# A change to a kernel

A Trainium2 kernel in raw Bass. Each change is traced through the code before it is run; then its result is given, and at the end why.

## The inputs

From the reference program:

~~~python
kernel_name = 'mk_xattn_ffn_d2_seqx_r8_cf6c20'
~~~

The reference program's inputs, by name, type and shape:

~~~text
x: float32 [2, 512, 128]
ctx_1024: float32 [2, 77, 128]
L0_xattn_Wqkv: float32 [384, 128]
L0_xattn_Wout: float32 [128, 128]
L0_xattn_b_out: float32 [128]
L0_xattn_Wgate: float32 [128, 128]
L0_xattn_b_gate: float32 [128]
L0_xattn_gamma: float32 [128]
L0_xattn_beta: float32 [128]
L0_ffn_Wg: float32 [128, 8]
L0_ffn_bg: float32 [8]
L0_ffn_W1: float32 [8, 128, 512]
L0_ffn_b1: float32 [8, 512]
L0_ffn_W2: float32 [8, 512, 128]
L0_ffn_b2: float32 [8, 128]
L1_xattn_W_Q: float32 [128, 128]
L1_xattn_b_Q: float32 [128]
L1_xattn_W_K: float32 [128, 128]
L1_xattn_b_K: float32 [128]
L1_xattn_W_V: float32 [128, 128]
L1_xattn_b_V: float32 [128]
L1_xattn_W_O: float32 [128, 128]
L1_xattn_b_O: float32 [128]
L1_ffn_router_w: float32 [8, 128]
L1_ffn_w1: float32 [8, 128, 512]
L1_ffn_w2: float32 [8, 512, 128]
~~~

## The kernel

This version passes the check below. Parts that the changes do not touch are left out, as marked.

~~~python
import numpy as np
import concourse.bass as bass
from concourse import mybir
from contextlib import ExitStack
B, T, D = 2, 512, 128
KV = 77
H, DH = 16, 8
P = 128
TILES = B * T // P
TB = T // P
KP = KV + 1
Q4 = 4
BN = 128
NEAR = P * BN // T + 2
LOW = 64
ST = 3 * H // Q4 * DH
GT = 2
GROUPS = TILES // GT
GQ = GT * P
UG = H // Q4
UNITS = UG * GROUPS
AHEAD = 2
# ... lines 23 to 25 left out
FC = FF // P
SLOT = 384
SC = SLOT // P
# ... lines 29 to 32 left out
NPAIR = B * T * K2
ROW = D + 1
CAP_D = int(1.25 * B * T * K2 / E) + 1
# ... lines 36 to 42 left out
C_COS, C_SIN, C_MASK = 0, T, 2 * T
# ... lines 44 to 47 left out
C_END = C_BCOL + TB * P
R_BOUT, R_BGATE, R_BO, R_BV, R_BG, R_B2 = 0, D, 2 * D, 3 * D, 4 * D, 4 * D + E
R_END = R_B2 + E * D
V_GAMMA, V_BETA, V_BOUT, V_BQ, V_BK, V_B1 = 0, 1, 2, 3, 4, 5
# ... lines 52 to 66 stand in the diff
               (0, "queries", 3), (1, "stack", 2), (2, "stack", 3)],
              [(-1, "tokens", 0), (-1, "queries", 0), (-1, "tokens", 1), (-1, "tokens", 2), (-1, "queries", 1),
               (-1, "stack", 0), (-1, "tokens", 3), (-1, "queries", 2), (-1, "stack", 1), (0, "queries", 3),
# ... lines 70 to 76 left out
DVE_QUERIES = [[(-1, "rotated", 0), (-1, "keys", 0), (-1, "rotated", 1), (-1, "stack", 0), (-1, "rotated", 2),
                (-1, "bias", 0), (-1, "stack", 1), (0, "rotated", 3), (1, "stack", 2), (1, "stack", 3),
                (3, "keys", 1)],
               [(-1, "sum", 0), (-1, "sum", 1), (-1, "norm", 0), (-1, "sum", 2), (-1, "norm", 1),
# ... lines 81 to 86 stand in the diff
def due(steps, u):
    for name, delay in steps.items():
        g, rest = divmod(u - delay - (UG - 1), UG)
# ... lines 90 to 92 left out
        elif rest == 0 and 0 <= g < GROUPS and not (g == GROUPS - 1 and name + "3" in steps):
            yield name, g
def bias_factors():
    pos = np.arange(BN, dtype=np.float64)
    dist = np.abs(pos[None, :] - pos[:, None])
    bias = np.exp(-dist * 0.1) - dist * 0.05
# ... lines 99 to 103 left out
    over_keys = bias @ weights(KV)
    over_tokens = weights(T)
    for t in range(TB):
        first = min(max(t * P * BN // T - 1, 0), BN - NEAR)
        yield over_keys[first:first + NEAR], over_tokens[first:first + NEAR, t * P:(t + 1) * P]
def constants():
# ... lines 110 to 112 left out
    freqs = np.arange(T, dtype=np.float32)[:, None] * inv_freq.astype(np.float32)[None, :]
    lane = np.arange(P) % DH
    angle = freqs[:, lane % half].T.astype(np.float32)
    c[:, C_COS:C_COS + T] = np.cos(angle.astype(np.float64))
    c[:, C_SIN:C_SIN + T] = np.where(lane[:, None] < half, -1.0, 1.0) * np.sin(angle.astype(np.float64))
    for t, (by_key, by_token) in enumerate(bias_factors()):
        for first in (0, LOW):
# ... lines 120 to 122 left out
    own = np.where(part < ST, part // DH % Q4, part - ST)
    c[:, C_MASK:C_MASK + Q4] = own == np.arange(Q4)[None, :]
    c[:, C_IOTA:C_IOTA + E] = np.arange(E)[None, :]
# ... lines 126 to 132 stand in the diff
    ACT = mybir.ActivationFunctionType
    AX = mybir.AxisListType
    with ExitStack() as stack:
        def sb(name, shape, dt=F32):
            return stack.enter_context(nc.sbuf_tensor(name, shape, dt))
        def sem(name):
            return stack.enter_context(nc.semaphore(name))
        sent = [nc.dram_tensor(f"sent{m}", (NSLOT, ROW), F32, kind="Internal").ap() for m in range(2)]
        back = [nc.dram_tensor(f"back{m}", (NPAIR, D), F32, kind="Internal").ap() for m in range(2)]
        cst = sb("cst", [P, C_END])
        sqw = sb("sqw", [P, len(W_NAMES), D])
        col = sb("col", [P, V_END])
        row = sb("row", [P, R_END])
# ... lines 146 to 160 left out
        norm = sb("norm", [P, TILES, D])
# ... lines 162 to 167 left out
        inT = sb("inT", [P, B, T])
# ... lines 169 to 171 left out
        qhi = sb("qhi", [P, 2, GQ], F32R)
        qlo = sb("qlo", [P, 2, GQ], F32R)
# ... lines 174 to 179 left out
        qst = sb("qst", [P, UG, B * T], F32R)
# ... lines 181 to 187 left out
        spare = sb("spare", [1, 4])
        one = sb("one", [1, P])
# ... lines 190 to 196 stand in the diff
        top = sb("top", [P, TILES, 8])
        topi = sb("topi", [P, TILES, 8], U32)
# ... lines 199 to 209 left out
        wtok = sb("wtok", [P, TILES, K2])
        xe = sb("xe", [P, E, SC, ROW])
# ... lines 212 to 217 stand in the diff
        raw = hT[:].rearrange("p a f s -> p (a f s)").rearrange("p (n e f) -> p n e f", e=PIECE, f=FF)
        most = sb("most", [P, 1])
        mostu = sb("mostu", [P, 1], U32)
        wover = sb("wover", [P, TILES, E])
        overh = hT[:].rearrange("p a f s -> p (a f s)")[:, 0:FC * T].rearrange("p (f t) -> p f t", f=FC)
        ps = stack.enter_context(nc.psum_tensor("ps", [P, 8, 512], F32))
        BS, BK, BNUM, BDEN, BY, BR = 0, 2, 4, 5, 6, 7
        STACK_BANKS = [BS, BK, BY, BNUM]
        def tokens_bank(g):
            return (BR, BNUM)[g % 2]
        def queries_bank(g):
            return (BY, BDEN)[g % 2]
        def weight(name):
            return sqw[:, W_NAMES.index(name), :]
# ... lines 232 to 234 left out
        s_cst = sem("constants_loaded")
        s_cstb = sem("bias_factors_loaded")
        s_h = sem("first_norm")
        s_rows = sem("row_loads")
# ... lines 239 to 264 left out
        s_qrep = sem("q_stacked")
        s_qstA = sem("q_stack_half_ACT")
        s_qstD = sem("q_stack_half_DVE")
# ... lines 268 to 277 left out
        s_bhigh = sem("bias_factors_high")
        s_bfac = sem("bias_factors")
# ... lines 280 to 289 stand in the diff
        s_base = sem("base_ready")
        s_pair = [sem(f"pair_numbers{m}") for m in range(2)]
# ... lines 292 to 294 left out
        s_log = [sem(f"logits{m}") for m in range(2)]
# ... lines 296 to 298 left out
        s_rank = [sem(f"ranks{m}") for m in range(2)]
        s_slot = [sem(f"slots{m}") for m in range(2)]
# ... lines 301 to 328 left out
        def overflows(eng):
            eng.wait_ge(s_most, 1)
            return eng.If(eng.value_load(mostu[0:1, 0:1], min_val=0, max_val=B * T) > SLOT)
        block = stack.enter_context(nc.Block())
        @block.sync
        def _(sp):
            xt = x.rearrange("b (t p) d -> p (b t) d", p=P)
            sp.dma_start(ctxs[:], ctx.rearrange("b k d -> k b d")).then_inc(s_ctx, 16)
            for b in range(B):
                sp.dma_start(xres[:, TB * b:TB * b + TB, :], xt[:, TB * b:TB * b + TB, :]).then_inc(s_x[b], 16)
            square = sq.rearrange("p (n d) -> p n d", d=D)
            sp.dma_start(sqw[:, 0:W_FIRST, :], square[:, 0:W_FIRST, :]).then_inc(s_sq, 16)
            sp.dma_start(sqw[:, W_FIRST:, :], square[:, W_FIRST:, :]).then_inc(s_rows, 16)
# ... lines 342 to 347 stand in the diff
                                 blank[:]).then_inc(s_blank[m], 16)
                for n in range(TILES):
                    sp.dma_start(back[m][n * GQ:(n + 1) * GQ, :].rearrange("(c p) d -> p c d", p=P),
                                 blank[:, 0:K2, 0:D]).then_inc(s_blank[m], 16)
            def first_weights(m, k):
                if k >= RAWS:
                    sp.wait_ge(s_w1lo[m], k - RAWS + 1)
                w = (w1b, w1d)[m].rearrange("p (n e f) -> p n e f", e=PIECE, f=FF)
                sp.dma_start(raw[:, k % RAWS], w[:, k]).then_inc(s_w1[k], 16)
            sp.wait_ge(s_set, 2)
# ... lines 358 to 360 left out
            sp.dma_start(w2[:], w2b.rearrange("p (e c d) -> p e c d", e=E, c=FC)).then_inc(s_w2[0], 16)
# ... lines 362 to 364 left out
            for m in range(2):
                sp.wait_ge(s_sent[m], 16 * NPAIR // P)
                for e in range(E):
                    if m == 1:
                        sp.wait_ge(s_pair[0], e + 1)
                        sp.wait_ge(s_xT[0], e + 1)
                    sp.dma_start(xe[:, e, :, :], sent[m][e * SLOT:(e + 1) * SLOT, :]
                                 .rearrange("(c p) d -> p c d", p=P)).then_inc(s_xe[e], 16)
                sp.wait_ge(s_back[m], 16 * E * SC)
                for g in range(GROUPS):
                    if m == 1:
                        sp.wait_ge(s_sum[0], GT * (g + 1))
                    sp.dma_start(got[:, GT * g:GT * g + GT, :, :],
                                 back[m][g * GQ * K2:(g + 1) * GQ * K2, :].rearrange("(t p k) d -> p t k d", p=P, k=K2))\
                      .then_inc(s_got[g], 16)
                if m == 0:
                    sp.wait_ge(s_down[0], E)
                    sp.wait_ge(s_sum[0], 1)
                    for k in range(RAWS):
                        first_weights(1, k)
                    sp.dma_start(w2[:], w2d.rearrange("p (e c d) -> p e c d", e=E, c=FC)).then_inc(s_w2[1], 16)
# ... lines 386 to 388 left out
            for g in range(GROUPS):
                sp.wait_ge(s_sum[1], GT * (g + 1))
                sp.dma_start(ot[:, GT * g:GT * g + GT, :], xres[:, GT * g:GT * g + GT, :]).then_inc(s_out, 16)
            sp.wait_ge(s_out, 16 * GROUPS)
        @block.gpsimd
        def _(pool):
# ... lines 395 to 400 left out
            pool.memset(one[:], 1.0).then_inc(s_iset, 1)
# ... lines 402 to 408 left out
            def link(ins):
                step[0] += 1
                ins.then_inc(s_pool, 1)
                pool.wait_ge(s_pool, step[0])
# ... lines 413 to 423 left out
            def send(m, g):
# ... lines 425 to 433 left out
            def residual(g):
                pool.wait_ge(s_hid[1], g + 1)
                pool.tensor_tensor(base[:, of_group(g), :], xres[:, of_group(g), :], hidk[:, of_group(g), 0, 0:D],
                                   ALU.add).then_inc(s_base, 1)
# ... lines 438 to 442 left out
            def route(m):
                for u in range(UNITS + max(POOL_STEPS[m].values())):
                    if u in WEIGHT_TURNS[m]:
                        low_weights(m, WEIGHT_TURNS[m].index(u))
                    for name, g in due(POOL_STEPS[m], u):
                        if name == "deviation":
                            deviations(of_group(g))
                        elif name == "residual":
                            if m == 1:
                                residual(g)
                        else:
                            send(m, g)
            def give_back(m):
                for e in range(E):
# ... lines 457 to 459 left out
                    pool.tensor_copy(pairu[:, e, :], xe[:, e, :, D]).then_inc(s_pair[m], 1)
# ... lines 461 to 468 left out
            def rotary_sum(g):
                pool.wait_ge(s_rope, g + 1)
                q = q32[:, g % 2, :]
                pool.tensor_tensor(q, q, ropeb[:, g % 2, :], ALU.add).then_inc(s_qsum, 1)
            def low_queries(g):
                pool.wait_ge(s_qhi, g + 1)
                if g >= 2:
                    pool.wait_ge(s_qrep, g - 1)
                pool.tensor_tensor(qlo[:, g % 2, :], q32[:, g % 2, :], qhi[:, g % 2, :].bitcast(F32), ALU.subtract)\
# ... lines 478 to 491 left out
            for b in range(B):
                deviations(of_batch(b))
# ... lines 494 to 500 stand in the diff
                pool.tensor_tensor(base[:, s, :], xres[:, s, :], hid[:, s, :], ALU.add).then_inc(s_hbase, 1)
                pool.tensor_tensor(hidb[:, s, :], hid[:, s, :],
                                   row[:, R_BOUT:R_BOUT + D].unsqueeze(1).broadcast_to([P, TB, D]),
                                   ALU.subtract).then_inc(s_hbase, 1)
            pool.tensor_copy(hidk[:, :, :, D], cst[:, C_PAIR:C_PAIR + TILES * K2].rearrange("p (t k) -> p t k", k=K2))\
# ... lines 506 to 515 left out
        def _(act):
            act.dma_start(col[:], cols).then_inc(s_cst, 16)
            act.dma_start(cst[:, 0:C_BROW], consts[:, 0:C_BROW]).then_inc(s_cst, 16)
            act.dma_start(cst[:, C_BROW:C_END], consts[:, C_BROW:C_END]).then_inc(s_cstb, 16)
            act.wait_ge(s_cst, 32)
            for b in range(B):
                own = cst[ST:ST + Q4, C_MASK:C_MASK + Q4].unsqueeze(1).unsqueeze(3).broadcast_to([Q4, UG, Q4, KP])
                act.activation(kst[ST:ST + Q4, b].rearrange("p (j q) k -> p j q k", j=UG), own, ACT.Identity)\
# ... lines 524 to 527 left out
            def load_table(func, n):
                act.activation(spare[0:1, n:n + 1], one[0:1, 0:1], func)
# ... lines 530 to 533 left out
            def attention(a, u):
                if u == 0:
                    maxima(a, 0)
                g, rest = divmod(u - AHEAD - 1, UG)
# ... lines 538 to 545 left out
                        act.wait_ge(s_pv[a], u - RING + 1)
                    act.activation(probT[0:KV, u % RING].rearrange("p (i q) t -> p i (q t)", i=2),
                                   ps[0:KV, BK:BK + 2, :], ACT.Exp).then_inc(s_exp[a], 1)
# ... lines 549 to 560 stand in the diff
                act.copy(hidk[:, s, 1, 0:D], hidk[:, s, 0, 0:D]).then_inc(s_hidk[m], 1)
            def turned(m, g):
                act.wait_ge(s_hTp[m], g + 1)
                b, at = divmod(g, GROUPS // B)
                act.copy(inT[:, b, GQ * at:GQ * at + GQ], ps[:, BR, 0:GQ]).then_inc(s_hTsb[m], 1)
# ... lines 566 to 572 stand in the diff
                    for f in range(FC):
                        n = FC * e + f
# ... lines 575 to 577 left out
                        bias = col[:, V_B1 + n:V_B1 + n + 1] if m == 0 else 0.0
                        act.activation(hT[:, e % 2, f, 0:CAP[m]], ps[:, 2 + n % 4, 0:CAP[m]], ACT.Silu,
                                       bias=bias).then_inc(s_silu[m], 1)
# ... lines 581 to 584 left out
            def attention_input(a, g):
# ... lines 586 to 588 left out
                if a == 0:
                    act.activation(dst, ps[:, tokens_bank(g), 0:GQ], ACT.Identity, scale=col[:, V_GAMMA:V_GAMMA + 1],
                                   bias=col[:, V_BETA:V_BETA + 1]).then_inc(s_inT, 1)
                else:
                    act.copy(dst, ps[:, tokens_bank(g), 0:GQ]).then_inc(s_inT, 1)
            def high_queries(a, g):
                if g >= 2:
                    act.wait_ge(s_qrep, GROUPS * a + g - 1)
                if a == 0:
                    act.wait_ge(s_qsum, g + 1)
                    act.copy(qhi[:, g % 2, :], q32[:, g % 2, :]).then_inc(s_qhi, 1)
                else:
                    act.wait_ge(s_q, GROUPS + g + 1)
                    act.activation(qhi[:, g % 2, :], ps[:, queries_bank(g), 0:GQ], ACT.Identity,
                                   bias=col[:, V_BQ:V_BQ + 1]).then_inc(s_qhi, 1)
            def stack_half(a, g):
                act.wait_ge(s_qrep, GROUPS * a + g + 1)
                act.copy(*stacked(g, 0)).then_inc(s_qstA, 1)
            def query_steps(a, turn):
                for name, g in at_turn(ACT_QUERIES[a], turn):
# ... lines 609 to 616 left out
            for a in range(2):
                query_steps(a, -1)
                load_table(ACT.Exp, 2 + a)
                for u in range(UNITS + max(ACT_STEPS[a].values())):
# ... lines 621 to 624 left out
                    for name, g in due(ACT_STEPS[a], u):
                        steps[name](a, g)
# ... lines 627 to 631 left out
                if a == 0:
                    with overflows(act):
                        for e in range(E):
                            for b in range(B):
                                n = B * e + b
                                for f in range(FC):
# ... lines 638 to 640 left out
                                    act.activation(overh[:, f, :], ps[:, f, :], ACT.Silu,
                                                   bias=col[:, V_B1 + FC * e + f:V_B1 + FC * e + f + 1])\
                                       .then_inc(s_osilu, 1)
        @block.vector
        def _(dve):
            order = {s_dve: 0, s_oorder: 0}
            def link(ins, on=s_dve):
                order[on] += 1
                ins.then_inc(on, 1)
                dve.wait_ge(on, order[on])
            def variances(src, n, at, parts=P):
                for k in range(n):
                    last = dve.bn_stats(stats[0:parts, at + k, :], src[:, k, :])
                link(last)
# ... lines 655 to 658 left out
            def normed(dst, src, n, at, parts=P):
                group[0] += 1
                dve.wait_ge(s_rstd, group[0])
                for k in range(n):
                    last = dve.tensor_scalar(dst[:, k, :], src[:, k, :], mv[0:parts, at + k, 0:1],
                                             rstd[0:parts, at + k:at + k + 1], ALU.subtract, ALU.mult)
# ... lines 665 to 670 left out
            def rows_of(g):
                return slice(GT * g, GT * g + GT)
            def attended(a, g):
                dve.wait_ge(s_nd[a], g + 1)
                b, at = divmod(g, GROUPS // B)
                link(dve.reciprocal(rden, numden[:, 1]))
# ... lines 677 to 687 stand in the diff
                if a == 0:
                    dve.wait_ge(s_tanh, g + 1)
                    dve.wait_ge(s_yread, g + 1)
                    link(dve.scalar_tensor_tensor(out=ytok[:, s, :], in0=norm[:, s, :], scalar=1.0, in1=ytok[:, s, :],
                                                  op0=ALU.add, op1=ALU.mult))
                    link(dve.scalar_tensor_tensor(out=xres[:, s, :], in0=ytok[:, s, :], scalar=0.5, in1=base[:, s, :],
                                                  op0=ALU.mult, op1=ALU.add))
                else:
                    dve.wait_ge(s_yz, GROUPS + g + 1)
                    bo = row[:, R_BO:R_BO + D].unsqueeze(1).broadcast_to([P, GT, D])
                    dve.tensor_tensor(ytok[:, s, :], ps[:, BY, 0:GQ].rearrange("p (t d) -> p t d", t=GT), bo, ALU.add)\
                       .then_inc(s_yread, 1)
                    dve.wait_ge(s_yread, GROUPS + g + 1)
                    link(dve.tensor_tensor(xres[:, s, :], xres[:, s, :], ytok[:, s, :], ALU.add))
                variances(xres[:, s, :], GT, GT * g)
            def hidden(m, g):
                if m == 1 and g == 0:
                    dve.wait_ge(s_sent[0], 16 * NPAIR // P)
                normed(hidk[:, rows_of(g), 0, 0:D], xres[:, rows_of(g), :], GT, GT * g).then_inc(s_hid[m], 1)
            def choose(m, g):
                s = rows_of(g)
                dve.wait_ge(s_log[m], g + 1)
                lp = ps[:, BR, 0:GT * E].rearrange("p (t e) -> p t e", t=GT)
                if m == 0:
                    bg = gbias[:].unsqueeze(1).broadcast_to([P, GT, E])
                    link(dve.scalar_tensor_tensor(out=logit[:, s, :], in0=lp, scalar=GATE_DIV, in1=bg,
                                                  op0=ALU.mult, op1=ALU.add))
                else:
                    link(dve.tensor_copy(logit[:, s, :], lp))
                for t in range(GT * g, GT * g + GT):
                    last = dve.max(top[:, t, :], logit[:, t, :])
                link(last)
# ... lines 720 to 723 left out
                dve.tensor_tensor(wdif[:, s], top[:, s, 1], top[:, s, 0], ALU.subtract).then_inc(s_dif[m], 1)
                dve.wait_ge(s_dve, order[s_dve])
                link(dve.tensor_copy(topf[:, s, :], topi[:, s, 0:K2]))
                iota = cst[:, C_IOTA:C_IOTA + E].unsqueeze(1).unsqueeze(1).broadcast_to([P, GT, K2, E])
                link(dve.tensor_tensor(pick[:, s], topf[:, s, :].unsqueeze(3).broadcast_to([P, GT, K2, E]), iota,
                                       ALU.is_equal))
                dve.tensor_tensor(picked[:, s, :], pick[:, s, 0, :], pick[:, s, 1, :], ALU.add).then_inc(s_pick[m], 1)
            def slots(m, g):
                s = rows_of(g)
                dve.wait_ge(s_rank[m], g + 1)
                rp = ps[:, BR, P:P + GT * E].rearrange("p (t e) -> p t e", t=GT)
                link(dve.tensor_tensor(ranked[:, s], pick[:, s], rp.unsqueeze(2).broadcast_to([P, GT, K2, E]), ALU.mult))
                link(dve.tensor_reduce(rank[:, s, :], ranked[:, s], AX.X, ALU.add))
                dve.tensor_scalar(over[:, s, :], rank[:, s, :], float(CAP[m]), float(NSLOT), ALU.is_ge, ALU.mult)
                link(dve.scalar_tensor_tensor(out=slot[:, s, :], in0=topf[:, s, :], scalar=float(SLOT),
                                              in1=rank[:, s, :], op0=ALU.mult, op1=ALU.add))
                dve.tensor_tensor(slotu[:, s, :], slot[:, s, :], over[:, s, :], ALU.add).then_inc(s_slot[m], 1)
# ... lines 741 to 743 left out
            def keys_and_values(a):
# ... lines 745 to 758 left out
                dve.tensor_tensor(klo[:], kT[:], khi[:].bitcast(F32), ALU.subtract).then_inc(s_ksplit, 1)
# ... lines 760 to 777 left out
            def next_context(m, g):
# ... lines 779 to 781 left out
            def next_parts(m, g):
                if g == GROUPS - 1:
                    keys_and_values(1)
            def next_keys(m, g):
# ... lines 786 to 788 left out
            steps = dict(attended=attended, projected=projected, residual=residual, hidden=hidden,
                         choose=choose, slots=slots, next_context=next_context, next_parts=next_parts,
                         next_keys=next_keys)
# ... lines 792 to 799 left out
            def low_queries(g):
                dve.wait_ge(s_qhi, GROUPS + g + 1)
                if g >= 2:
                    dve.wait_ge(s_qrep, GROUPS + g - 1)
# ... lines 804 to 806 left out
            def stack_half(a, g):
                dve.wait_ge(s_qrep, GROUPS * a + g + 1)
                dve.tensor_copy(*stacked(g, 1)).then_inc(s_qstD, 1)
            def experts(m):
                def rows(e):
# ... lines 812 to 844 left out
            def combine(m, g):
# ... lines 846 to 854 left out
                for t in tiles:
                    dve.scalar_tensor_tensor(out=xres[:, t, :], in0=got[:, t, 1, :], scalar=wtok[:, t, 1:2],
                                             in1=norm[:, t, :], op0=ALU.mult, op1=ALU.add).then_inc(s_sum[m], 1)
            def before_attention(g):
                combine(0, g)
                dve.wait_ge(s_sum[0], GT * (g + 1))
                variances(xres[:, rows_of(g), :], GT, GT * g)
            def attention_norm(g):
                normed(norm[:, rows_of(g), :], xres[:, rows_of(g), :], GT, GT * g).then_inc(s_norm, 1)
            def bias_parts():
                dve.wait_ge(s_cstb, 16)
                by_key = cst[:, C_BROW:C_BROW + TB * KP].rearrange("p (t k) -> p t k", t=TB)
                dve.tensor_copy(btok[:], cst[:, C_BCOL:C_BCOL + TB * P].rearrange("p (t k) -> p t k", t=TB)).then_inc(s_bfac, 1)
                dve.tensor_copy(bkey[:], by_key).then_inc(s_bhigh, 1)
                dve.wait_ge(s_bhigh, 1)
                dve.tensor_tensor(bkey[LOW:P], by_key[LOW:P], bkey[LOW:P].bitcast(F32), ALU.subtract).then_inc(s_bfac, 1)
# ... lines 871 to 882 left out
            dve.wait_ge(s_cst, 32)
            dve.wait_ge(s_ctxT, 1)
            dve.tensor_scalar(kinT[:], ps[:, 0, 0:B * KV].rearrange("p (b k) -> p b k", b=B),
                              col[:, V_GAMMA:V_GAMMA + 1], col[:, V_BETA:V_BETA + 1], ALU.mult, ALU.add)\
               .then_inc(s_kin, 1)
            for b in range(B):
                s = slice(TB * b, TB * b + TB)
                normed(norm[:, s, :], hid[:, s, :], TB, TB * b).then_inc(s_norm, 1)
                if b == 0:
                    keys_and_values(0)
            def query_steps(a, turn):
                for name, g in at_turn(DVE_QUERIES[a], turn):
                    if name == "sum":
                        before_attention(g)
                    elif name == "norm":
# ... lines 898 to 904 left out
                    elif name == "keys":
                        stack_keys(0, g)
# ... lines 907 to 916 stand in the diff
            experts(0)
            with overflows(dve):
                link(dve.tensor_tensor(ranked[:], pick[:], over[:].unsqueeze(3).broadcast_to([P, TILES, K2, E]),
                                       ALU.mult), s_oorder)
                link(dve.tensor_tensor(ranked[:], ranked[:], wtok[:].unsqueeze(3).broadcast_to([P, TILES, K2, E]),
                                       ALU.mult), s_oorder)
                link(dve.tensor_tensor(wover[:], ranked[:, :, 0, :], ranked[:, :, 1, :], ALU.add), s_oorder)
                link(dve.tensor_scalar(wover[:], wover[:], 1.0 / NSLOT, None, ALU.mult), s_oorder)
                for e in range(E):
                    b2 = row[:, R_B2 + e * D:R_B2 + (e + 1) * D].unsqueeze(1).broadcast_to([P, TB, D])
                    for b in range(B):
                        dve.wait_ge(s_odown, B * e + b + 1)
                        y = ytok[:, 0:TB, :]
                        dve.tensor_tensor(y, ps[:, 4, :].rearrange("p (t d) -> p t d", t=TB), b2, ALU.add)\
                           .then_inc(s_osum, 1)
                        dve.wait_ge(s_osum, B * e + b + 1)
                        for k in range(TB):
                            t = TB * b + k
                            last = dve.scalar_tensor_tensor(out=xres[:, t, :], in0=y[:, k, :], scalar=wover[:, t, e:e + 1],
                                                            in1=xres[:, t, :], op0=ALU.mult, op1=ALU.add)
                        link(last, s_oorder)
            query_steps(1, -1)
            for u in range(UNITS + max(DVE_STEPS[1].values())):
                attention(1, u)
                query_steps(1, u)
                for name, g in due(DVE_STEPS[1], u):
                    steps[name](1, g)
# ... lines 944 to 947 left out
        def _(pe):
            def warm_up(n, bank=BR):
# ... lines 950 to 956 left out
            def scores(a, u):
                b, at, j = place(u)
                if j == 0:
                    pe.wait_ge(s_qstA, GROUPS * a + u // UG + 1)
                    pe.wait_ge(s_qstD, GROUPS * a + u // UG + 1)
# ... lines 962 to 976 left out
            def shifted_scores(a, u):
                b, at, j = place(u)
                pe.wait_ge(s_pkTsb[a], u + 1)
                if u == 0:
                    pe.wait_ge(s_qstA, GROUPS * a + 2)
                    pe.wait_ge(s_qstD, GROUPS * a + 2)
# ... lines 983 to 986 left out
                for q in range(Q4):
# ... lines 988 to 990 left out
                    for i in range(GT if a == 0 else 0):
                        t = (at // P + i) % TB
                        o = GQ * (q % 2) + i * P
                        last = pe.matmul(ps[0:KP, BK + q // 2, o:o + P], bkey[0:LOW + NEAR, t, :],
                                         btok[0:LOW + NEAR, t, :], start=False, stop=(i == GT - 1))
                last.then_inc(s_st[a], 1)
            def attend(a, u):
                b, at, j = place(u)
                pe.wait_ge(s_exp[a], u + 1)
                if u == 0:
                    pe.wait_ge(s_qstA, GROUPS * (a + 1))
                    pe.wait_ge(s_qstD, GROUPS * (a + 1))
# ... lines 1003 to 1009 left out
                                         start=(j == 0), stop=(j == UG - 1))
                last.then_inc(s_pv[a], 1)
# ... lines 1012 to 1035 stand in the diff
                    pe.wait_ge(s_slot[m], g)
                if m == 1 and g == 0:
                    pe.wait_ge(s_inT, 2 * GROUPS)
                transposed(BR, lambda k: hidk[:, GT * g + k, 0, 0:D], GT).then_inc(s_hTp[m], 1)
            def logits(m, g):
                pe.wait_ge(s_hTsb[m], g + 1)
                b, at = divmod(g, GROUPS // B)
                for k in range(GT):
                    q0 = GQ * at + k * P
                    last = pe.matmul(ps[:, BR, k * E:(k + 1) * E], inT[:, b, q0:q0 + P], router[:, m, :],
                                     start=True, stop=True)
                last.then_inc(s_log[m], 1)
            def ranks(m, g):
                pe.wait_ge(s_pick[m], g + 1)
                for k in range(GT):
                    t = GT * g + k
                    for s in range(t + 1):
                        last = pe.matmul(ps[:, BR, P + k * E:P + (k + 1) * E], tri[:] if s == t else ones[:],
                                         picked[:, s, :], start=(s == 0), stop=(s == t))
                if m == 0 and g == GROUPS - 1:
                    for t in range(TILES):
                        last = pe.matmul(ps[:, BR, 2 * P:2 * P + E], ones[:], picked[:, t, :],
                                         start=(t == 0), stop=(t == TILES - 1))
                last.then_inc(s_rank[m], 1)
            def project_kv(a):
                pe.wait_ge(s_kin, a + 1)
                names = (("k0", 0), ("k0p", 256)) if a == 0 else (("k1", 0),)
                for name, at in names:
                    pe.matmul(ps[:, 2, at:at + B * KV], weight(name), kinT[:].rearrange("p b k -> p (b k)"),
                              start=True, stop=True)
                for b in range(B):
                    last = pe.matmul(ps[0:KV, 3, b * D:(b + 1) * D], kinT[:, b, :], weight(f"v{a}"),
# ... lines 1068 to 1078 left out
            def next_context(m, g):
# ... lines 1080 to 1082 left out
            def next_parts(m, g):
                if g == GROUPS - 1:
                    pe.wait_ge(s_exp[0], UNITS)
                    project_kv(1)
            def next_keys(m, g):
# ... lines 1088 to 1095 stand in the diff
                    pe.wait_ge(s_kvfree, 1)
                for j in range(UG):
                    for i, part in enumerate((qhi, qlo)):
                        last = pe.matmul(ps[0:ST, STACK_BANKS[g] + j // 2, GQ * (j % 2):GQ * (j % 2) + GQ], sel[:, i, j, :],
                                         part[:, g % 2, :], start=(i == 0), stop=(i == 1))
                last.then_inc(s_qrep, 1)
            def tokens_in(a, g):
# ... lines 1103 to 1107 left out
                transposed(tokens_bank(g), lambda k: norm[:, GT * g + k, :], GT).then_inc(s_inTp, 1)
            def project_q(a, g):
# ... lines 1110 to 1114 left out
                last = pe.matmul(ps[:, queries_bank(g), 0:GQ], weight(f"q{a}"), q, start=True, stop=True)
                if a == 0:
                    last = pe.matmul(ps[:, queries_bank(g), GQ:2 * GQ], weight("q0p"), q, start=True, stop=True)
                last.then_inc(s_q, 1)
            def query_steps(a, turn):
                for name, g in at_turn(PE_QUERIES[a], turn):
# ... lines 1121 to 1128 left out
            def attention(a):
                query_steps(a, -1)
                scores(a, 0)
                query_steps(a, 0)
                maxima(a, 0)
# ... lines 1134 to 1139 stand in the diff
                    if u + 1 < UNITS:
                        maxima(a, u + 1)
                    if u + 2 < UNITS:
                        scores(a, u + 2)
                    if AHEAD <= u < UNITS + AHEAD:
                        attend(a, u - AHEAD)
                    if u >= UNITS + AHEAD:
                        warm_up(WARM_TAIL[a], 1)
                    for name, g in due(PE_STEPS[a], u):
                        steps[name](a, g)
            def experts(m):
# ... lines 1151 to 1157 left out
                def rows_in(e):
# ... lines 1159 to 1161 left out
                    for c in range(SC):
                        n = chunk_rows(EVEN[m], c)
                        last = pe.matmul(ps[:, e % 2, c * P:c * P + n], xe[0:n, e, c, 0:D], ident[0:n, 0:n],
# ... lines 1165 to 1201 left out
            pe.wait_ge(s_sq, 16)
            project_kv(0)
# ... lines 1204 to 1210 stand in the diff
            with overflows(pe):
                for e in range(E):
# ... lines 1213 to 1237 left out
def kernel(x, ctx_1024, L0_xattn_Wqkv, L0_xattn_Wout, L0_xattn_b_out, L0_xattn_Wgate, L0_xattn_b_gate,
           L0_xattn_gamma, L0_xattn_beta, L0_ffn_Wg, L0_ffn_bg, L0_ffn_W1, L0_ffn_b1, L0_ffn_W2, L0_ffn_b2,
           L1_xattn_W_Q, L1_xattn_b_Q, L1_xattn_W_K, L1_xattn_b_K, L1_xattn_W_V, L1_xattn_b_V,
           L1_xattn_W_O, L1_xattn_b_O, L1_ffn_router_w, L1_ffn_w1, L1_ffn_w2):
# ... lines 1242 to 1245 left out
    wq, wk, wv = wqkv[:D].T, wqkv[D:2 * D].T, wqkv[2 * D:].T
    square = [grouped(wq), grouped(partner(wq)), grouped(wk), grouped(partner(wk)), wv, a["L0_xattn_Wout"].T, a["L0_xattn_Wgate"].T,
              grouped(a["L1_xattn_W_Q"]), grouped(a["L1_xattn_W_K"]), a["L1_xattn_W_V"], a["L1_xattn_W_O"]]
    b1 = a["L0_ffn_b1"].reshape(E * FC, P).T
    cols = [a["L0_xattn_gamma"][:, None], a["L0_xattn_beta"][:, None], a["L0_xattn_b_out"][:, None],
            grouped(a["L1_xattn_b_Q"][None, :]).T, grouped(a["L1_xattn_b_K"][None, :]).T, b1]
    rows = [a["L0_xattn_b_out"], a["L0_xattn_b_gate"], a["L1_xattn_b_O"], a["L1_xattn_b_V"], a["L0_ffn_bg"],
# ... lines 1253 to 1255 left out
    def down(w):
        return w.reshape(E, FC, P, D).transpose(2, 0, 1, 3).reshape(P, E * FC * D)
# ... lines 1258 to 1264 stand in the diff
    arrays = {k: np.ascontiguousarray(v) for k, v in arrays.items()}
    nc = bacc.Bacc("TRN2", target_bir_lowering=False, num_devices=1)
    args = [nc.dram_tensor(k, v.shape, mybir.dt.from_np(v.dtype), kind="ExternalInput").ap() for k, v in arrays.items()]
    out = nc.dram_tensor("out", (B, T, D), mybir.dt.float32, kind="ExternalOutput").ap()
    two_block_kernel(nc, *args, out)
    r = run_bass_kernel_spmd(nc, [arrays], core_ids=[0])
    return r.results[0]["out"]
~~~

## The check

Each version is built for the chip and then run in the instruction-level simulator with its race detector on. The run must end, and the outputs must be finite and agree with the reference within bounds. A version can fail by a data race, a semaphore race, a deadlock, NaN or inf, wrong values, a read of memory that it has not written, or a refusal by the build. The simulator fills memory that was never written with NaN and refuses most reads of bytes that still belong to an earlier tile.

## Change 1, to the kernel above

~~~diff
--- before.py
+++ after.py
@@ -52,15 +52,15 @@
 V_END = V_B1 + E * FC
 W_FIRST = 5
 W_NAMES = ["q0", "q0p", "k0", "k0p", "v0", "out0", "gate0", "q1", "k1", "v1", "o1"]
-PE_STEPS = [dict(gate3=5, project=4, gate=7, turn=9, logits=10, ranks=11, next_context=8, next_parts=10,
-                 next_keys=11, turn3=7, logits3=9, ranks3=10),
+PE_STEPS = [dict(project=4, turn=8, logits=9, ranks=10, next_context=8, next_parts=10, next_keys=11,
+                 turn3=6, logits3=8, ranks3=9),
             dict(project=4, turn=7, logits=7, ranks=9)]
-DVE_STEPS = [dict(attended=5, projected3=6, residual3=7, hidden3=9, projected=8, residual=9, hidden=10,
-                  choose=12, slots=13, next_context=11, next_parts=13, next_keys=14, choose3=11, slots3=12),
+DVE_STEPS = [dict(attended=5, projected3=6, residual3=6, hidden3=8, projected=7, residual=7, hidden=9,
+                  choose=11, slots=12, next_context=12, next_parts=13, next_keys=14, choose3=10, slots3=11),
              dict(attended=5, residual=7, hidden=8, choose=10, slots=11)]
-ACT_STEPS = [dict(projected3=4, tanh3=5, projected=5, tanh=7, copies=8, turned=9),
+ACT_STEPS = [dict(tanh3=4, tanh=5, copies=8, turned=8),
              dict(copies=9, turned=7)]
-POOL_STEPS = [dict(deviation=10, residual=12, send=15),
+POOL_STEPS = [dict(deviation=9, residual=12, send=14),
               dict(deviation=5, residual=7, send=10)]
 PE_QUERIES = [[(-1, "tokens", 0), (-1, "queries", 0), (-1, "keys", 0), (-1, "tokens", 1), (-1, "tokens", 2),
                (-1, "queries", 1), (-1, "stack", 0), (-1, "queries", 2), (-1, "tokens", 3), (-1, "stack", 1),
@@ -81,6 +81,7 @@
                 (-1, "sum", 3), (-1, "norm", 2), (-1, "norm", 3), (-1, "low", 0), (-1, "low", 1),
                 (-1, "stack", 0), (-1, "low", 2), (-1, "stack", 1), (0, "low", 3), (1, "stack", 2),
                 (2, "stack", 3)]]
+GATE_TURN = 4
 WEIGHT_TURNS = [[6, 7, 8, 9], [3, 4, 5, 6]]
 def at_turn(queries, turn):
     return [(name, g) for when, name, g in queries if when == turn]
@@ -126,7 +127,7 @@
     token = np.arange(TILES)[None, :, None] * P + np.arange(P)[:, None, None]
     c[:, C_PAIR:C_PAIR + TILES * K2] = (token * K2 + np.arange(K2)).reshape(P, TILES * K2)
     return c
-def two_block_kernel(nc, x, ctx, consts, sq, cols, rows, wg, wr, w1b, w2b, w1d, w2d, out):
+def two_block_kernel(nc, x, ctx, consts, sq, cols, rows, wg, wr, wo, w1b, w2b, w1d, w2d, out):
     F32, BF16, U32 = mybir.dt.float32, mybir.dt.bfloat16, mybir.dt.uint32
     F32R = mybir.dt.float32r
     ALU = mybir.AluOpType
@@ -190,7 +191,6 @@
         attT = sb("attT", [P, B, T])
         numden = cst[:, 0:2 * GQ].rearrange("p (i t) -> p i t", i=2)
         rden = cst[:, 2 * GQ:3 * GQ]
-        yT = cst[:, 3 * GQ:4 * GQ]
         ytok = hidb
         gbias = sb("gbias", [P, E])
         logit = sb("logit", [P, TILES, E])
@@ -212,6 +212,10 @@
         xhi = sb("xhi", [P, 2, SLOT], F32R)
         xlo = sb("xlo", [P, 2, SLOT], F32R)
         hT = sb("hT", [P, 2, FC, SLOT])
+        outer = attT[:, 1, P:2 * P]
+        gatef = xe[0:1, 0, 0, 0:D]
+        gater = qhi[0:LOW + 1, 0, :]
+        gateo = qlo[0:LOW + 1, 0, 0:D]
         ye = probT[:].rearrange("p g h q -> p (g h q)")[:, 0:E * SC * D].rearrange("p (e c d) -> p e c d", e=E, c=SC)
         got = xe[:].rearrange("p e c d -> p (e c d)")[:, 0:TILES * K2 * D]\
             .rearrange("p (t k d) -> p t k d", t=TILES, k=K2)
@@ -280,10 +284,10 @@
         s_pv = [sem(f"attended{m}") for m in range(2)]
         s_nd = [sem(f"attended_in_sbuf{m}") for m in range(2)]
         s_att = [sem(f"attT_ready{m}") for m in range(2)]
-        s_yT = sem("yT_in_sbuf")
+        s_gatep = sem("gate_weights_projected")
+        s_gate = sem("gate_weights_folded")
         s_yz = sem("y_projected")
         s_yread = sem("y_read")
-        s_z = sem("gate_projected")
         s_tanh = sem("gate_tanh")
         s_hbase = sem("residual_ready")
         s_hidk = [sem(f"moe_rows{m}") for m in range(2)]
@@ -342,6 +346,7 @@
             sp.dma_start(row[:], rows.broadcast_to([P, R_END])).then_inc(s_rows, 16)
             sp.dma_start(router[:, 0, :], wg).then_inc(s_rows, 16)
             sp.dma_start(router[:, 1, :], wr).then_inc(s_rows, 16)
+            sp.dma_start(outer, wo).then_inc(s_rows, 16)
             def blanks(m):
                 for e in range(E):
                     sp.dma_start(sent[m][e * SLOT:(e + 1) * SLOT, :].rearrange("(c p) d -> p c d", p=P),
@@ -494,7 +499,7 @@
             for g in range(GROUPS):
                 rotary_sum(g)
                 low_queries(g)
-            pool.wait_ge(s_rows, 64)
+            pool.wait_ge(s_rows, 80)
             pool.wait_ge(s_cst, 32)
             for b in range(B):
                 s = of_batch(b)
@@ -549,12 +554,9 @@
                 if u + 1 < UNITS:
                     maxima(a, u + 1)
             def tanh(a, g):
-                act.wait_ge(s_z, g + 1)
-                act.activation(norm[:, GT * g:GT * g + GT, :], ps[:, BY, 0:GQ].rearrange("p (t d) -> p t d", t=GT),
+                act.wait_ge(s_yz, g + 1)
+                act.activation(norm[:, GT * g:GT * g + GT, :], ps[:, BY, :].rearrange("p (t n d) -> p t n d", t=GT, n=2)[:, :, 1],
                                ACT.Tanh, scale=0.5).then_inc(s_tanh, 1)
-            def projected(a, g):
-                act.wait_ge(s_yz, g + 1)
-                act.activation(yT, ps[:, BY, 0:GQ], ACT.Identity, bias=col[:, V_BOUT:V_BOUT + 1]).then_inc(s_yT, 1)
             def copies(m, g):
                 act.wait_ge(s_hid[m], g + 1)
                 s = slice(GT * g, GT * g + GT)
@@ -566,7 +568,7 @@
             def weights(m):
                 act.wait_ge(s_dif[m], GROUPS)
                 act.activation(wexp[:], wdif[:], ACT.Exp).then_inc(s_wexp[m], 1)
-            steps = dict(projected=projected, tanh=tanh, copies=copies, turned=turned)
+            steps = dict(tanh=tanh, copies=copies, turned=turned)
             def experts(m):
                 act.wait_ge(s_w1lo[m], PIECES)
                 for e in range(E):
@@ -677,11 +679,10 @@
                 dve.tensor_tensor(attT[:, b, GQ * at:GQ * at + GQ], numden[:, 0], rden, ALU.mult)\
                    .then_inc(s_att[a], 1)
             def projected(a, g):
-                dve.wait_ge(s_yz, g + 1)
-                dve.wait_ge(s_yT, g + 1)
+                dve.wait_ge(s_tanh, g + 1)
                 if g == 0:
                     dve.wait_ge(s_hbase, 2 * B)
-                dve.tensor_tensor(ytok[:, rows_of(g), :], ps[:, BY, GQ:2 * GQ].rearrange("p (t d) -> p t d", t=GT),
+                dve.tensor_tensor(ytok[:, rows_of(g), :], ps[:, BY, :].rearrange("p (t n d) -> p t n d", t=GT, n=2)[:, :, 0],
                                   hidb[:, rows_of(g), :], ALU.subtract).then_inc(s_yread, 1)
             def residual(a, g):
                 s = rows_of(g)
@@ -907,10 +908,23 @@
                     else:
                         bias_parts()
             query_steps(0, -1)
-            dve.wait_ge(s_rows, 64)
+            dve.wait_ge(s_rows, 80)
             link(dve.tensor_scalar(gbias[:], row[:, R_BG:R_BG + E], GATE_DIV, None, ALU.mult))
+            def gate_weights():
+                dve.wait_ge(s_gatep, 1)
+                dve.wait_ge(s_qrep, 3)
+                dve.wait_ge(s_rows, 80)
+                dve.memset(gateo.bitcast(F32), 1.0)
+                link(dve.memset(gater.bitcast(F32), 0.0))
+                dve.tensor_copy(weight("gate0"), ps[:, BR, 0:D])
+                link(dve.tensor_tensor(gatef, ps[0:1, BR, D:2 * D], row[0:1, R_BGATE:R_BGATE + D], ALU.add))
+                link(dve.tensor_copy(gater[0:1, D:2 * D], gatef))
+                dve.tensor_tensor(gater[LOW:LOW + 1, D:2 * D], gatef, gater[0:1, D:2 * D].bitcast(F32), ALU.subtract)\
+                   .then_inc(s_gate, 1)
             for u in range(UNITS + max(DVE_STEPS[0].values())):
                 attention(0, u)
+                if u == GATE_TURN + AHEAD:
+                    gate_weights()
                 query_steps(0, u)
                 for name, g in due(DVE_STEPS[0], u):
                     steps[name](0, g)
@@ -1012,24 +1026,23 @@
             def project(a, g):
                 pe.wait_ge(s_att[a], g + 1)
                 if g >= 1:
-                    pe.wait_ge(s_tanh if a == 0 else s_yread, g if a == 0 else GROUPS + g)
+                    pe.wait_ge(s_yread, GROUPS * a + g)
+                    if a == 0:
+                        pe.wait_ge(s_tanh, g)
+                if a == 0 and g == 0:
+                    pe.wait_ge(s_gate, 1)
                 b, at = divmod(g, GROUPS // B)
                 q0 = GQ * at
-                if a == 0:
-                    pe.matmul(ps[:, BY, 0:GQ], weight("out0"), attT[:, b, q0:q0 + GQ], start=True, stop=True)
+                both = sqw[:, W_NAMES.index("out0"):W_NAMES.index("gate0") + 1, :].rearrange("p n d -> p (n d)")
                 for k in range(GT):
-                    o = (GQ if a == 0 else 0) + k * D
-                    last = pe.matmul(ps[:, BY, o:o + D], attT[:, b, q0 + k * P:q0 + (k + 1) * P],
-                                     weight("out0" if a == 0 else "o1"), start=True, stop=True)
+                    tile = attT[:, b, q0 + k * P:q0 + (k + 1) * P]
+                    if a == 0:
+                        o = ps[:, BY, k * GQ:(k + 1) * GQ]
+                        pe.matmul(o, gateo, gater, start=True, stop=False)
+                        last = pe.matmul(o, tile, both, start=False, stop=True)
+                    else:
+                        last = pe.matmul(ps[:, BY, k * D:(k + 1) * D], tile, weight("o1"), start=True, stop=True)
                 last.then_inc(s_yz, 1)
-            def gate(a, g):
-                pe.wait_ge(s_yT, g + 1)
-                pe.wait_ge(s_yread, g + 1)
-                for k in range(GT):
-                    z = ps[:, BY, k * D:(k + 1) * D]
-                    pe.matmul(z, one[:], row[0:1, R_BGATE:R_BGATE + D], start=True, stop=False)
-                    last = pe.matmul(z, yT[:, k * P:(k + 1) * P], weight("gate0"), start=False, stop=True)
-                last.then_inc(s_z, 1)
             def turn(m, g):
                 pe.wait_ge(s_hid[m], g + 1)
                 if g >= 1:
@@ -1088,8 +1101,16 @@
                 if g == GROUPS - 1:
                     pe.wait_ge(s_nd[0], GROUPS)
                     stack_k(1)
-            steps = dict(project=project, gate=gate, turn=turn, logits=logits, ranks=ranks, next_context=next_context,
+            steps = dict(project=project, turn=turn, logits=logits, ranks=ranks, next_context=next_context,
                          next_parts=next_parts, next_keys=next_keys)
+            def gate_weights():
+                pe.wait_ge(s_rows, 80)
+                pe.wait_ge(s_cst, 16)
+                pe.wait_ge(s_qstA, 3)
+                pe.wait_ge(s_qstD, 3)
+                pe.matmul(ps[:, BR, 0:D], outer, weight("gate0"), start=True, stop=True)
+                pe.matmul(ps[0:1, BR, D:2 * D], col[:, V_BOUT:V_BOUT + 1], weight("gate0"), start=True, stop=True)\
+                  .then_inc(s_gatep, 1)
             def stack_q(a, g):
                 pe.wait_ge(s_qlo, GROUPS * a + g + 1)
                 if a == 0 and g == 1:
@@ -1134,6 +1155,8 @@
                 scores(a, 1)
                 query_steps(a, 1)
                 for u in range(UNITS + max(PE_STEPS[a].values())):
+                    if a == 0 and u == GATE_TURN:
+                        gate_weights()
                     if u < UNITS:
                         shifted_scores(a, u)
                     query_steps(a, u + 2)
@@ -1204,7 +1227,7 @@
             pe.wait_ge(s_set, 11)
             pe.wait_ge(s_kones, B)
             pe.wait_ge(s_iset, 8)
-            pe.wait_ge(s_rows, 64)
+            pe.wait_ge(s_rows, 80)
             attention(0)
             experts(0)
             pe.wait_ge(s_ye[0], E)
@@ -1258,7 +1281,7 @@
     arrays = {
         "x": a["x"], "ctx": a["ctx_1024"], "consts": constants(), "square": np.concatenate(square, axis=1),
         "cols": np.concatenate(cols, axis=1), "rows": np.concatenate(rows)[None, :],
-        "wg": a["L0_ffn_Wg"], "wr": a["L1_ffn_router_w"].T,
+        "wg": a["L0_ffn_Wg"], "wr": a["L1_ffn_router_w"].T, "wo": a["L0_xattn_Wout"],
         "w1b": up(a["L0_ffn_W1"]), "w2b": down(a["L0_ffn_W2"]),
         "w1d": up(a["L1_ffn_w1"]), "w2d": down(a["L1_ffn_w2"]),
     }
~~~

### Trace

1. The hunks in order.
- Step tables: PE, ACT, DVE and Pool delays shift. PE `gate`/`gate3` and ACT `projected` go.
- `GATE_TURN = 4`, and a new argument `wo`.
- `yT` removed. New views: `outer` on attT[:,1,128:256], `gatef` on xe partition 0, `gater` on qhi slot 0, `gateo` on qlo slot 0 (65 partitions each).
- `s_yT` and `s_z` removed; `s_gatep` and `s_gate` added.
- SP adds a fifth DMA on `s_rows`; its waits become 80.
- ACT `tanh` reads odd 128-column blocks of BY on `s_yz`. DVE `projected` waits `s_tanh` and reads even blocks.
- DVE `gate_weights` at u=6, PE `gate_weights` at u=4 in bank BR.
- PE `project` emits bias and both products in BY.

2. Algebra. `weight("out0")` is Wout.T, `outer` is Wout, `weight("gate0")` is Wgate.T. A matmul gives lhsT.T @ rhs, so `outer` against gate0 is Wout.T·Wgate.T, the folded matrix. `col[:, V_BOUT:V_BOUT + 1]` (K=128, M=1) gives b_out·Wgate.T on partition 0. DVE adds `R_BGATE`. That equals the old z; `both` spans indices 5 and 6, 256 columns. The first 128 columns of `gater` are 0, so y stays without b_out, which `hidb` = hid − b_out still supplies.

3. Bias operand. Partition 0 holds the rounded bias, partition 64 its remainder, the others zero; `gateo` is ones over 65 partitions. The linked memset precedes both partial writes, and FIFO puts the `gateo` memset before it. The last subtract has both inputs on partition 0, output on 64, a quadrant start. The PSUM add has one PSUM input. Each output is 256 fp32 columns, two fill BY's 512. Both memsets go through `bitcast(F32)`. Could the build refuse those for fp32r operands? The Trainium skill does not say; the values 0 and 1 are exact.

4. `s_rows`: tail of sqw, row, two routers, outer make 5×16 = 80. The printed waits on Pool, DVE and PE are all 80. Waits in omitted lines cannot be checked.

5. `pe.wait_ge(s_cst, 16)`: two ACT DMAs add 16 each to `s_cst`, so 16 could be a mixture. The Trainium skill's DMA page warns of exactly that with two DMAs in flight. Are both still in flight? ACT runs `act.wait_ge(s_cst, 32)` before the kst activations, and PE runs `pe.wait_ge(s_kones, B)` before `attention(0)`. The tail of those kst writes' statement is omitted, but the name and count B match that loop. If so, both loads are ordered before this wait, so no increment is concurrent with it.

6. `outer` lifetime. attT[:,1,128:256] belongs to group 2 (b=1, columns 0..255). `attended(0,2)` runs at DVE u = 5+3+8 = 16. DVE has waited `s_gatep` at u=6, so PE has finished reading. Closed.

7. `qhi`/`qlo` slot 0 serve groups 0 and 2. `dve.wait_ge(s_qrep, 3)` follows stack_q(2), which itself waits `s_qlo` 3, so reads and writes of slot 0 are over. Group 3 uses slot 1. In block 1, ACT `high_queries(1,0)` waits `s_q` ≥ 5, signalled by a PE matmul issued after all `project(0,·)`; matmuls complete in program order. Closed.

8. `gatef` in xe. The printed loads of xe come after `s_sent[0]`, which needs Pool sends, which need slots from DVE well after u=6. Whether an early buffer such as `blank` aliases xe is in omitted lines; that remains open.

9. Bank BR at PE u=4. Earlier users include tokens 0 and 2, read by ACT, and stack 2, whose second half DVE reads from BR; `s_qstA` ≥ 3 and `s_qstD` ≥ 3 follow through project_q and stack_q(2). attend(0) at u=2 already demanded 4, so these waits never stall. The next printed BR write is turn(0), u=11, which needs `s_hid` 1 from DVE u=12, after DVE read BR at u=6. Gate0's overwrite waits `s_gatep`; PE reads the new value after `s_gate`.

10. Does the gate hand-over deadlock? DVE u=6 needs scores(6), which PE issues in its u=4 pass after the gate matmuls. project(0) at PE u=7 waits `s_gate` from DVE u=6 and `s_att` 1 from DVE u=8; scores(8) went out at PE u=6. No cycle.

11. Bank BY. Removed waits: `s_yT`, `s_z`, gate's `s_yread`, and `s_yz` in both `projected`. Now project(g) waits `s_yread` g and `s_tanh` g; tanh(g) waits `s_yz`; projected(g) waits `s_tanh`, so ACT and DVE do not collide. Group 0's earlier tenants, queries 2 and stack 2, are closed by the qst waits. DVE order at one turn is projected then residual, as in the dictionary, also for the 3-variants at 6.

12. Middle trip. PE u=15: project(2) waits `s_yread` 2 (DVE u=14) and `s_att` 3 (DVE u=16); turn(1) waits `s_slot` 1 (slots(0), DVE u=15), whose rank came at PE u=13, and `s_hid` 2 (DVE u=16, Pool deviation(1) at 16, before send(0) at 17). ACT tanh(1) at 12 precedes projected(1) at DVE 14. Closed.

13. Last trip. PE u=21 holds ranks(2) (10+3+8) and turn(3) (6+15). turn(3) needs `s_slot` 3, and slots(2) needs that rank; `ranks` stands before `turn3` in the dictionary, so it is issued first. At DVE u=23 hidden(3) comes before slots(2): it needs Pool deviation(3) at 24, before send(2) at 25. send(1) at Pool 21 needs slots(1) of DVE 19. At ACT u=19 tanh(3) precedes turned(2), and PE u=19 issues project(3) before turn(2).

14. Tail: logits(3) PE 23, choose DVE 25, ranks PE 24, slots DVE 26, next_context DVE 27, for which PE next_parts at 25 waits; nothing DVE needs by 27 lies past PE 24. Ranges reach the ends: Pool 30 covers send(3) at 29, ACT 24 covers 23.

15. Weighing: no certain fault appears. The riskiest new access is the slot-0 reuse of qhi/qlo, closed by `dve.wait_ge(s_qrep, 3)`. Remaining doubts are the partial `s_cst` wait, covered by `s_kones`, and xe's unseen aliases. The version is expected to pass.

Verdict before the run: it passes the check (chance of passing: 71 in 100).

### Result

The version passed the check. It also gave the right result on a Trainium2 chip.

## Why change 1 passed

A near version failed with a data race:

~~~text
PsumBankConflict: PSUM bank conflict (core 0): DVE READ(ps) and the earlier Activation READ(ps) both use PSUM bank 6, partitions 0-31, and nothing orders them: the earlier instruction is Activation instruction #43 and engine DVE is only synchronized with Activation instructions through #38.
Prior Instruction I-727 : ACT Activation wait:S[y_projected]>=1 out=[dt.float32@norm_set:[[1024, 128], [1, 256]]] in=[dt.float32@ps_set+3200:[[4096, 128], [256, 2], [1, 128]], 0, 0.5, 0] func=ActivationFunctionType.Tanh  update:S[gate_tanh]++1
[cut]
~~~

From that version to this one:

~~~diff
--- before.py
+++ after.py
@@ -680,5 +680,5 @@
                    .then_inc(s_att[a], 1)
             def projected(a, g):
-                dve.wait_ge(s_yz, g + 1)
+                dve.wait_ge(s_tanh, g + 1)
                 if g == 0:
                     dve.wait_ge(s_hbase, 2 * B)
~~~

The weak spot is PSUM bank 6 (`BY`). One matmul per tile of `both` now leaves y in the even 128-column blocks and the gate in the odd blocks of one bank. ACT's `tanh` reads the odd blocks and DVE's `projected` the even ones, both fed by the same `project(g)`.

ACT waits `act.wait_ge(s_yz, g + 1)`. DVE waits `dve.wait_ge(s_tanh, g + 1)`, which only the Tanh activation increments, so the two reads follow each other. The next `project` writes the bank after both: `pe.wait_ge(s_yread, GROUPS * a + g)` and, for block 0, `pe.wait_ge(s_tanh, g)`.

The near version had `dve.wait_ge(s_yz, g + 1)` in `projected`, so one PE increment released both readers. Its message names a DVE READ(ps) against Activation instruction #43, the Tanh with `update:S[gate_tanh]`. Its input offset 3200 is 6·512 + 128, the first odd block of bank 6. DVE was synchronized with ACT only through #38. That the DVE read is the one in `projected` is likely, since the message does not print it, but only its wait differs.

The rule is in the message and in the Trainium skill's PSUM page: two engines may not access one bank and 32-partition quadrant at once, reads against reads and disjoint columns included. The near version on a chip: not run.

The trace in hindsight. Step 11 decided it: "projected(g) waits `s_tanh`, so ACT and DVE do not collide" is the very line in which the near version differs. Step 15 ranked the slot-0 reuse of `qhi` and `qlo` as riskier; the run shown broke at the bank instead.

Step 11 also listed "queries 2 and stack 2" as bank 6's earlier tenants. `queries_bank` gives `BY` for every even g, so they are queries 0, queries 2 and stack 2; the qst waits still cover them.

The recounted turns in steps 10, 12, 13 and 14 hold. The result settles for the checker the fp32r memset through `bitcast(F32)`, the partial `s_cst` wait and the aliases of `xe`. Steps 4, 5 and 8 rested partly on left-out lines.

To carry over. When a change puts two results in one PSUM bank and gives them to two engines, check that one reader waits on the other's completion semaphore, since disjoint columns and a shared producer wait do not separate them.
